# A change to a kernel

A Trainium2 kernel in Tile. Each change is traced through the code before it is run; then its result is given, and at the end why.

## The inputs

The reference program's inputs, by name, type and shape:

~~~text
L0_attn_u: float32 [2, 1024, 128]
L0_attn_W_in: float32 [772, 128]
L0_attn_conv_w: float32 [512, 4]
L0_attn_conv_b: float32 [512]
L0_attn_dt_bias: float32 [4]
L0_attn_A_log: float32 [4]
L0_attn_D: float32 [4]
L0_attn_norm_weight: float32 [256]
L0_attn_W_out: float32 [128, 256]
L0_ffn_w1: float32 [8, 128, 64]
L0_ffn_b1: float32 [8, 64]
L0_ffn_w2: float32 [8, 64, 128]
L0_ffn_b2: float32 [8, 128]
L0_ffn_centroids: float32 [8, 128]
L0_ffn_w_route: float32 [8, 128]
L1_attn_Wq: float32 [128, 128]
L1_attn_Wk: float32 [128, 128]
L1_attn_Wv: float32 [128, 128]
L1_attn_Wb: float32 [128]
L1_attn_ln_g: float32 [128]
L1_attn_ln_b: float32 [128]
L1_ffn_router_w: float32 [8, 128]
L1_ffn_experts_bias: float32 [8]
L1_ffn_w1: float32 [8, 128, 256]
L1_ffn_w3: float32 [8, 128, 256]
L1_ffn_w2: float32 [8, 256, 128]
L1_ffn_sw1: float32 [1, 128, 256]
L1_ffn_sw3: float32 [1, 128, 256]
L1_ffn_sw2: float32 [1, 256, 128]
L2_attn_ln_g: float32 [128]
L2_attn_ln_b: float32 [128]
L2_attn_w_qkv: float32 [128, 384]
L2_attn_b_qkv: float32 [384]
L2_attn_w_gate: float32 [128, 128]
L2_attn_b_gate: float32 [128]
L2_attn_w_proj: float32 [128, 128]
L2_attn_b_proj: float32 [128]
L2_ffn_norm1_w: float32 [128]
L2_ffn_Wq: float32 [128, 128]
L2_ffn_Wk: float32 [128, 32]
L2_ffn_Wv: float32 [128, 32]
L2_ffn_Wo: float32 [128, 128]
L2_ffn_norm2_w: float32 [128]
L2_ffn_router_w: float32 [128, 8]
L2_ffn_router_b: float32 [8]
L2_ffn_W1: float32 [8, 128, 512]
L2_ffn_b1: float32 [8, 512]
L2_ffn_W2: float32 [8, 128, 512]
L2_ffn_b2: float32 [8, 512]
L2_ffn_W3: float32 [8, 512, 128]
L2_ffn_b3: float32 [8, 128]
L3_attn_norm_w: float32 [128]
L3_attn_op_w: float32 [128, 128]
L3_attn_op_b: float32 [128]
L3_attn_f_in_w: float32 [514, 64]
L3_attn_f_conv_w: float32 [384, 4]
L3_attn_f_conv_b: float32 [384]
L3_attn_f_dt_bias: float32 [2]
L3_attn_f_A_log: float32 [2]
L3_attn_f_D: float32 [2]
L3_attn_f_gnorm_w: float32 [128]
L3_attn_f_outp_w: float32 [64, 128]
L3_attn_b_in_w: float32 [514, 64]
L3_attn_b_conv_w: float32 [384, 4]
L3_attn_b_conv_b: float32 [384]
L3_attn_b_dt_bias: float32 [2]
L3_attn_b_A_log: float32 [2]
L3_attn_b_D: float32 [2]
L3_attn_b_gnorm_w: float32 [128]
L3_attn_b_outp_w: float32 [64, 128]
L3_ffn_router_w: float32 [16, 128]
L3_ffn_router_bias: float32 [16]
L3_ffn_up_proj: float32 [16, 128, 64]
L3_ffn_gate_proj: float32 [16, 128, 64]
L3_ffn_down_proj: float32 [16, 64, 128]
L3_ffn_sh_gate: float32 [128, 128]
L3_ffn_sh_up: float32 [128, 128]
L3_ffn_sh_down: float32 [128, 128]
~~~

## The kernel

This version passes the check below. Parts that the changes do not touch are left out, as marked.

~~~python
from contextlib import ExitStack
import numpy as np
import concourse.bacc as bacc
import concourse.bass as bass
import concourse.tile as tile
from concourse import mybir
from concourse.bass_utils import run_bass_kernel_spmd
F32 = mybir.dt.float32
F32R = mybir.dt.float32r
AF = mybir.ActivationFunctionType
ALU = mybir.AluOpType
AX = mybir.AxisListType
PSUM = bass.MemoryType.PSUM
P = 128
NB, SEQ = 2, 1024
T = NB * SEQ
NT = T // P
TPB = SEQ // P
G = 4
NG = NT // G
BIG = 1e30
class Pack:
    def __init__(self):
        self.parts, self.at, self.n = [], {}, 0
    def add(self, name, a):
        a = np.asarray(a)
        rows, dims = a.shape[0], a.shape[1:]
        flat = np.zeros((P, int(np.prod(dims))), np.float32)
        flat[:rows] = a.reshape(rows, -1)
        self.at[name] = (rows, self.n, dims)
        self.parts.append(flat)
        self.n += flat.shape[1]
    def array(self):
        return np.ascontiguousarray(np.concatenate(self.parts, axis=1))
class View:
    def __init__(self, t, pack):
        self.t, self.at = t, pack.at
    def __getitem__(self, name):
        rows, off, dims = self.at[name]
        n = int(np.prod(dims))
        ap = self.t[:rows, off : off + n]
        if len(dims) == 2:
            ap = ap.rearrange("p (a b) -> p a b", b=dims[1])
        elif len(dims) == 3:
            ap = ap.rearrange("p (a b c) -> p a b c", b=dims[1], c=dims[2])
        return ap
def rows_to_all(v):
    v = np.asarray(v).reshape(-1)
    return np.broadcast_to(v, (P, v.shape[0]))
def per_channel(v, blocks):
    v = np.asarray(v)
    v = v.reshape((blocks, P) + v.shape[1:])
    return np.moveaxis(v, 0, 1)
# ... lines 54 to 69 left out
        same = row // (2 * b) == col // (2 * b)
# ... lines 71 to 79 left out
    half = P // 2
# ... lines 81 to 104 left out
def pack_l1(i):
    k = Pack()
    k.add("wq", i["L1_attn_Wq"])
    k.add("wkvb", np.concatenate([np.asarray(i["L1_attn_Wk"]), np.asarray(i["L1_attn_Wv"]), np.asarray(i["L1_attn_Wb"])[:, None]], 1))
    k.add("g", rows_to_all(i["L1_attn_ln_g"]))
    k.add("b", rows_to_all(i["L1_attn_ln_b"]))
    k.add("wr", np.asarray(i["L1_ffn_router_w"]).T)
    k.add("br", rows_to_all(i["L1_ffn_experts_bias"]))
    return k
# ... lines 114 to 157 left out
class Kern:
    def __init__(self, tc, c):
        self.tc, self.nc, self.c = tc, tc.nc, c
        self.turn = 0
    def copy(self, out, in_):
        self.turn += 1
        if self.turn % 2:
            self.nc.scalar.copy(out, in_)
        else:
            self.nc.vector.tensor_copy(out, in_)
    def mm(self, out, lhsT, rhs, start=True, stop=True):
        self.nc.tensor.matmul(out, lhsT=lhsT, rhs=rhs, start=start, stop=stop)
    def to_feature_major(self, ps, src, dst, g):
        pt = ps.tile([P, G, P], F32, name="tp", tag="ps")
        for j in range(G):
            self.nc.tensor.transpose(pt[:, j, :], src(g * G + j), self.c["ident"])
        self.copy(dst[:, g * G * P : (g + 1) * G * P], pt.rearrange("p a b -> p (a b)"))
    def rsqrt(self, out, in_, mul, eps):
        nc = self.nc
        nc.vector.tensor_scalar(out, in_, mul, eps, ALU.mult, ALU.add)
        nc.scalar.activation(out, out, AF.Sqrt)
        nc.vector.reciprocal(out, out)
    def moments(self, pool, src, n, eps, tag):
        nc = self.nc
        mv = pool.tile([P, n, 2], F32, name=tag + "mv", tag=tag + "mv")
        rs = pool.tile([P, n], F32, name=tag + "rs", tag=tag + "rs")
        for j in range(n):
            st = pool.tile([P, 6], F32, name=tag + "st", tag=tag + "st", bufs=4)
            nc.vector.bn_stats(st, src(j))
            nc.vector.bn_aggr(mv[:, j, :], st)
        self.rsqrt(rs, mv[:, :, 1], 1.0, eps)
        return mv, rs
    def normalise(self, pool, ps, x, xn, xT):
        for g in range(NG):
            mv, rs = self.moments(pool, lambda j: x[:, g * G + j, :], G, 1e-5, "ln")
            for j in range(G):
                i = g * G + j
                self.nc.vector.tensor_scalar(xn[:, i, :], x[:, i, :], mv[:, j, 0:1], rs[:, j : j + 1], ALU.subtract, ALU.mult)
            self.to_feature_major(ps, lambda i: xn[:, i, :], xT, g)
    def sumsq(self, pool, out, in_):
        junk = pool.tile([P, in_.free_size()], F32, name="junk", tag="junk", bufs=2)
        self.nc.scalar.activation(junk, in_, AF.Square, accum_out=out)
    def softplus(self, pool, out, x, shape):
        nc = self.nc
        t = lambda n: pool.tile(shape, F32, name="sp" + n, tag="sp" + n)
# ... lines 203 to 215 left out
    def top2(self, pool, lg, E):
# ... lines 217 to 220 left out
        for n in range(2):
            t = lambda s, w: pool.tile(w, F32, name=f"r{s}{n}", tag=f"r{s}{n}")
# ... lines 223 to 229 left out
            if n == 0:
                rest = pool.tile(big, F32, name="rrest", tag="rrest")
# ... lines 232 to 234 left out
    def top2_weights(self, pool, lg, E):
# ... lines 236 to 238 left out
        d = pool.tile([P, NT], F32, name="rd", tag="rd")
        w = pool.tile([P, NT], F32, name="rw", tag="rw")
        comb = pool.tile(big, F32, name="comb", tag="comb")
# ... lines 242 to 250 left out
    def logits(self, pool, ps, xT, w, bias, E):
        pl = ps.tile([P, NT, E], F32, name="plg", tag="ps")
        for i in range(NT):
            self.mm(pl[:, i, :], xT[:, i * P : (i + 1) * P], w)
        lg = pool.tile([P, NT, E], F32, name="lg", tag="lg")
        self.nc.vector.tensor_add(lg, pl, bias.unsqueeze(1).to_broadcast([P, NT, E]))
        return lg
    def expert_bias(self, pool, ps, comb, bias, acc, add):
        E = 8
        for g in range(NG):
            pt = ps.tile([P, G, P], F32, name="pct", tag="ps")
            for j in range(G):
                self.mm(pt[:E, j, :], comb[:, g * G + j, :], self.c["ident"])
            ct = pool.tile([E, G, P], F32, name="combT", tag="combT", bufs=2)
            self.copy(ct, pt[:E])
            pb = ps.tile([P, G, P], F32, name="pcb", tag="ps")
# ... lines 267 to 273 left out
    def add_scaled(self, acc, i, out, w):
        self.nc.vector.scalar_tensor_tensor(acc[:, i, :], out, w, acc[:, i, :], ALU.mult, ALU.add)
    def mamba(self, pool, ps, m):
        nc, c = self.nc, self.c
        H, back, xT, d = m["H"], m["back"], m["xT"], m["tag"]
        CX = 64 * H
        nx = CX // P
        nblk = nx + 2
        upto, after = (c["ge"], c["lt"]) if back else (c["le"], c["gt"])
        NH = NT * H
        sz = pool.tile([P, NT, CX], F32, name=d + "sz", tag=d + "sz")
        dtr = pool.tile([P, NT, H], F32, name=d + "dtr", tag=d + "dtr")
        for i in range(NT):
            pz = ps.tile([P, CX + H], F32, name="pz", tag="ps")
# ... lines 288 to 290 left out
        small = lambda n: pool.tile([P, NT, H], F32, name=d + n, tag=d + n)
        dt, dA = small("dt"), small("dA")
        self.softplus(pool, dt, dtr, [P, NT, H])
        na = pool.tile([P, H], F32, name=d + "na", tag=d + "na")
# ... lines 295 to 297 left out
        pc = ps.tile([P, 3, NH], F32, name="pc", tag="ps")
# ... lines 299 to 301 left out
        cA = pool.tile([P, NT, H], F32, name=d + "cA", tag=d + "cA")
        ex = pool.tile([P, 3, NT, H], F32, name=d + "ex", tag=d + "ex")
# ... lines 304 to 306 left out
        yd = pool.tile([P, NT, H], F32, name=d + "rv", tag=d + "rv")
        nc.vector.tensor_mul(yd, ex[:, 1], dt)
        for b in range(NB):
            xr = pool.tile([P, nblk, SEQ + 3], F32, name="xr", tag="xr")
            xs = pool.tile([P, nblk, SEQ], F32, name="xs", tag="xs")
# ... lines 312 to 314 left out
            for k in range(nblk):
                for h in range(SEQ // 512):
                    px = ps.tile([P, 512], F32, name="px", tag="ps")
# ... lines 318 to 326 left out
            for n, t in enumerate(order):
# ... lines 328 to 332 left out
                pt = ps.tile([P, nx + 1, P], F32, name="pt", tag="ps")
                for k in range(nx + 1):
                    nc.tensor.transpose(pt[:, k, :], xs[:, k, now], c["ident"])
                px = pt[:, :nx, :].rearrange("p a b -> p (a b)").rearrange("p (h q) -> p h q", q=64)
                xdt = pool.tile(wide, F32, name="xdt", tag="xdt", bufs=2)
                nc.vector.tensor_mul(xdt, px, col(dt))
                y = pool.tile(wide, F32, name="y", tag="y", bufs=2)
                nc.vector.tensor_mul(y, px, m["D"].unsqueeze(2).to_broadcast(wide))
                pcb = ps.tile([P, P], F32, name="pcb", tag="ps")
                self.mm(pcb, Bf, Cf)
                cb = pool.tile([P, P], F32, name="cbm", tag="cbm", bufs=2)
                nc.vector.tensor_mul(cb, pcb, upto)
                lay = [P, H, P]
                da = pool.tile(lay, F32, name="da", tag="da", bufs=2)
                nc.gpsimd.tensor_mul(da, upto.unsqueeze(1).to_broadcast(lay), dA[:, i, :].unsqueeze(2).to_broadcast(lay))
                pd = ps.tile(lay, F32, name="pd", tag="ps")
                self.mm(pd.rearrange("p a b -> p (a b)"), c["ones"], da.rearrange("p a b -> p (a b)"))
                M = pool.tile(lay, F32, name="M", tag="M", bufs=2)
# ... lines 351 to 354 left out
                py = ps.tile([P, 2, CX], F32, name="py", tag="ps")
# ... lines 356 to 358 left out
                if state is not None:
                    self.mm(py[:, 1, :], Cf, state.rearrange("p h q -> p (h q)"))
                    yi = pool.tile(wide, F32, name="yi", tag="yi", bufs=2)
                    nc.vector.tensor_mul(yi, py[:, 1, :].rearrange("p (h q) -> p h q", q=64), col(eA))
                    nc.gpsimd.tensor_add(y, y, yi)
                if n < TPB - 1:
                    Bt = pool.tile([P, P], F32, name="Bt", tag="Bt", bufs=2)
                    nc.scalar.copy(Bt, pt[:, nx, :])
                    xst = pool.tile(wide, F32, name="xst", tag="xst", bufs=2)
                    nc.vector.tensor_mul(xst, px, col(yd))
                    pst = ps.tile([P, CX], F32, name="pst", tag="ps")
                    self.mm(pst, Bt, xst.rearrange("p h q -> p (h q)"))
                    p3 = pst.rearrange("p (h q) -> p h q", q=64)
                    new = pool.tile(wide, F32, name="state", tag="state", bufs=3)
# ... lines 373 to 381 left out
    def project_out(self, pool, ps, i, y, nx, w, out):
        nc = self.nc
        pt = ps.tile([P, nx, P], F32, name="pyt", tag="ps")
        for k in range(nx):
            nc.tensor.transpose(pt[:, k, :], y[:, k * P : (k + 1) * P], self.c["ident"])
        yT = pool.tile([P, nx, P], F32, name="yT", tag="yT", bufs=2)
        self.copy(yT, pt)
        po = ps.tile([P, P], F32, name="pyo", tag="ps")
        for k in range(nx):
            self.mm(po, yT[:, k, :], w[:, k, :], k == 0, k == nx - 1)
        self.copy(out, po)
def grp(a, g):
    return a[:, g * G : (g + 1) * G, :]
def layer0(K, x, xn, xT, w):
    nc, tc, c = K.nc, K.tc, K.c
    with ExitStack() as es:
        pa = es.enter_context(tc.tile_pool(name="a0", bufs=1))
        pf = es.enter_context(tc.tile_pool(name="f0", bufs=1))
        sa = es.enter_context(tc.tile_pool(name="sa0", bufs=5, space=PSUM))
        sf = es.enter_context(tc.tile_pool(name="sf0", bufs=3, space=PSUM))
        K.normalise(pf, sf, x, xn, xT)
        s = pa.tile([P, NT, P], F32, name="s")
        ssq = pa.tile([P, NT], F32, name="ssq")
        wo = pa.tile([P, 2, P], F32, name="wo")
        for k in range(2):
            nc.vector.tensor_scalar_mul(wo[:, k, :], w["wo"][:, k, :], w["nw"][:, k : k + 1])
        def out(i, y):
            K.sumsq(pa, ssq[:, i : i + 1], y)
            K.project_out(pa, sa, i, y, 2, wo, s[:, i, :])
        K.mamba(pa, sa, dict(H=4, back=False, xT=xT, tag="m", wz=w["wz"], wx=w["wx"], cw=w["cw"], cb=w["cb"], dt_bias=w["dt_bias"], A_log=w["A_log"], D=w["D"], out=out))
        K.rsqrt(ssq, ssq, 1.0 / 256, 1e-5)
        cs = pf.tile([8, 1], F32, name="cs")
        cn = pf.tile([8, P], F32, name="cn")
# ... lines 415 to 419 left out
        pcn = sf.tile([P, 8], F32, name="pcn", tag="ps")
        K.mm(pcn, cn, c["ident"][:8, :8])
        wr = pf.tile([P, 16], F32, name="wr")
        nc.vector.tensor_copy(wr[:, :8], pcn)
        nc.vector.tensor_copy(wr[:, 8:], w["wr"])
        rn = pf.tile([P, NT], F32, name="rn")
# ... lines 426 to 430 left out
        pl = sf.tile([P, NT, 16], F32, name="pl", tag="ps")
# ... lines 432 to 434 left out
        lg = pf.tile(big, F32, name="lg")
        nc.vector.tensor_mul(lg, pl[:, :, :8], rn.unsqueeze(2).to_broadcast(big))
        nc.vector.tensor_add(lg, lg, pl[:, :, 8:])
        (m1, _), (m2, _) = K.top2(pf, lg, 8)
        keep = pf.tile(big, F32, name="keep")
        gates = pf.tile(big, F32, name="gates")
# ... lines 441 to 444 left out
        gs = pf.tile([P, NT], F32, name="gs")
# ... lines 446 to 448 left out
        acc = pf.tile([P, NT, P], F32, name="acc")
        K.expert_bias(pf, sf, gates, w["b2"], acc, None)
        for g in range(NG):
            hT = pf.tile([P, 4, 512], F32, name="hT", bufs=2)
            for k in range(4):
                ph = sf.tile([P, 512], F32, name="ph", tag="ps")
                K.mm(ph, w["w1"][:, k * P : (k + 1) * P], xT[:, g * 512 : (g + 1) * 512])
                nc.scalar.activation(hT[:, k, :], ph, AF.Gelu, bias=w["b1"][:, k : k + 1])
            for j in range(G):
                i = g * G + j
                po = [sf.tile([P, 4, P], F32, name="po", tag="ps") for _ in range(2)]
# ... lines 460 to 471 left out
def layer1(K, x, xn, xT, w, inp):
    nc, tc, c = K.nc, K.tc, K.c
    four = [P, G, P]
    with ExitStack() as es:
        pa = es.enter_context(tc.tile_pool(name="a1", bufs=1))
        pg = es.enter_context(tc.tile_pool(name="g1", bufs=1))
        pf = es.enter_context(tc.tile_pool(name="f1", bufs=1))
        sa = es.enter_context(tc.tile_pool(name="sa1", bufs=4, space=PSUM))
        sf = es.enter_context(tc.tile_pool(name="sf1", bufs=4, space=PSUM))
        K.normalise(pf, sf, x, xn, xT)
        big = lambda n: pa.tile([P, NT, P], F32, name=n)
        kn, qT, WT, TV, AT, o = big("kn"), big("qT"), big("WT"), big("TV"), big("AT"), big("o")
        for g in range(NG):
            tmp = lambda n, bufs=1: pg.tile(four, F32, name=n, tag=n, bufs=bufs)
            flat = lambda a: a.rearrange("p a b -> p (a b)")
            kr, vb, kb = tmp("kr"), tmp("vb"), tmp("kb")
            beta = pg.tile([P, G], F32, name="beta", bufs=2)
            kk = pg.tile([P, G], F32, name="kk", bufs=2)
            for j in range(G):
                i = g * G + j
                pk = sa.tile([P, 257], F32, name="pk", tag="ps")
# ... lines 493 to 506 left out
            pq = sa.tile([P, 512], F32, name="pq", tag="ps")
# ... lines 508 to 510 left out
            for src, dst in ((kg, kT), (kb, kbT)):
                pt = sa.tile(four, F32, name="pkt", tag="ps")
                for j in range(G):
                    nc.tensor.transpose(pt[:, j, :], src[:, j, :], c["ident"])
                K.copy(dst, pt)
            LT = tmp("LT")
            pl = sa.tile(four, F32, name="pLT", tag="ps")
# ... lines 518 to 520 left out
            pl = sa.tile(four, F32, name="pAT", tag="ps")
# ... lines 522 to 525 left out
            for lv in range(7):
# ... lines 527 to 529 left out
                if lv == 0:
                    nc.vector.tensor_sub(TTn, c["ident"].unsqueeze(1).to_broadcast(four), Lm)
                    pt = sa.tile(four, F32, name="pT0", tag="ps")
                    for j in range(G):
                        nc.tensor.transpose(pt[:, j, :], TTn[:, j, :], c["ident"])
                    Tm = tmp("T", 2)
                    K.copy(Tm, pt)
                    TT = TTn
                    continue
                pu = sa.tile(four, F32, name="pU", tag="ps")
                for j in range(G):
                    K.mm(pu[:, j, :], Lm[:, j, :], Tm[:, j, :])
                U = tmp("U", 2)
                K.copy(U, pu)
                pt = sa.tile(four, F32, name="pTT", tag="ps")
# ... lines 545 to 547 left out
                if lv < 6:
                    pt = sa.tile(four, F32, name="pT", tag="ps")
# ... lines 550 to 554 left out
                TT = TTn
            pt = sa.tile(four, F32, name="pW", tag="ps")
# ... lines 557 to 559 left out
            pt = sa.tile(four, F32, name="pTV", tag="ps")
# ... lines 561 to 563 left out
        S = [None] * NB
        for t in range(TPB):
            for b in range(NB):
                i = b * TPB + t
                po = sa.tile([P, P], F32, name="pO", tag="ps")
                if t == 0:
                    u = TV[:, i, :]
                else:
                    pw = sa.tile([P, P], F32, name="pWS", tag="ps")
                    K.mm(pw, WT[:, i, :], S[b])
                    u = pg.tile([P, P], F32, name="u", tag="u", bufs=4)
# ... lines 575 to 578 left out
                if t < TPB - 1:
                    psn = sa.tile([P, P], F32, name="pS", tag="ps")
                    K.mm(psn, kn[:, i, :], u)
                    Sn = pg.tile([P, P], F32, name="S", tag="S", bufs=4)
# ... lines 583 to 595 left out
        acc = pf.tile([P, NT, P], F32, name="acc")
        for e in range(-1, 8):
            w1, w3, w2 = (inp[n][e] if e >= 0 else inp["s" + n][0] for n in ("w1", "w3", "w2"))
            t13 = pf.tile([P, 2, 256], F32, name="t13", bufs=3)
            t2 = pf.tile([P, 2, P], F32, name="t2", bufs=3)
# ... lines 601 to 603 left out
            for g in range(NG):
                rhs = xT[:, g * 512 : (g + 1) * 512]
                hT = pf.tile([P, 2, 512], F32, name="hT", bufs=2)
                for k in range(2):
                    pgt = sf.tile([P, 512], F32, name="pgt", tag="ps")
                    put = sf.tile([P, 512], F32, name="put", tag="ps")
                    K.mm(pgt, t13[:, 0, k * P : (k + 1) * P], rhs)
                    K.mm(put, t13[:, 1, k * P : (k + 1) * P], rhs)
                    sg = pf.tile([P, 512], F32, name="sg", bufs=2)
                    nc.scalar.activation(sg, pgt, AF.Silu)
                    nc.vector.tensor_mul(hT[:, k, :], sg, put)
                po = sf.tile(four, F32, name="po", tag="ps")
# ... lines 616 to 627 left out
def layer2(K, x, xn, xT, w, inp):
    nc, tc, c = K.nc, K.tc, K.c
    four = [P, G, P]
    flat = lambda a: a.rearrange("p a b -> p (a b)")
    with ExitStack() as es:
        keep = es.enter_context(tc.tile_pool(name="k2", bufs=1))
        s = keep.tile([P, NT, P], F32, name="s")
        h = keep.tile([P, NT, P], F32, name="h")
        with ExitStack() as e1:
            pa = e1.enter_context(tc.tile_pool(name="a2", bufs=1))
            pf = e1.enter_context(tc.tile_pool(name="f2", bufs=1))
            sm = e1.enter_context(tc.tile_pool(name="sm2", bufs=2, space=PSUM))
            sf = e1.enter_context(tc.tile_pool(name="sf2", bufs=3, space=PSUM))
            so = e1.enter_context(tc.tile_pool(name="so2", bufs=1, space=PSUM))
            K.normalise(pf, sf, x, xn, xT)
            linear_attention(K, pa, sf, xn, xT, w, s)
            softmax_attention(K, pf, sf, sm, so, xn, w, h)
        with ExitStack() as e2:
            pf = e2.enter_context(tc.tile_pool(name="m2", bufs=1))
            sf = e2.enter_context(tc.tile_pool(name="sm2", bufs=8, space=PSUM))
            hT = pf.tile([P, T], F32, name="hnT")
            rs = pf.tile([P, NT], F32, name="rs")
            for g in range(NG):
# ... lines 651 to 653 left out
                hn = pf.tile(four, F32, name="hn", bufs=2)
# ... lines 655 to 659 left out
            acc = pf.tile([P, NT, P], F32, name="acc")
            K.expert_bias(pf, sf, comb, w["b3"], acc, h)
            for e in range(8):
                t1 = pf.tile([P, 512], F32, name="t1", bufs=3)
                t2 = pf.tile([P, 512], F32, name="t2", bufs=3)
                t3 = pf.tile([P, 4, P], F32, name="t3", bufs=3)
# ... lines 666 to 668 left out
                for g in range(NG):
                    rhs = hT[:, g * 512 : (g + 1) * 512]
                    hh = pf.tile([P, 4, 512], F32, name="hh", bufs=2)
                    for k in range(4):
                        at = slice(e * 4 + k, e * 4 + k + 1)
                        p1 = sf.tile([P, 512], F32, name="p1", tag="ps")
                        p2 = sf.tile([P, 512], F32, name="p2", tag="ps")
                        K.mm(p1, t1[:, k * P : (k + 1) * P], rhs)
                        K.mm(p2, t2[:, k * P : (k + 1) * P], rhs)
                        sg = pf.tile([P, 512], F32, name="sg", bufs=3)
                        nc.scalar.activation(sg, p1, AF.Silu, bias=w["b1"][:, at])
                        nc.vector.scalar_tensor_tensor(hh[:, k, :], p2, w["b2"][:, at], sg, ALU.add, ALU.mult)
                    po = sf.tile(four, F32, name="po", tag="ps")
# ... lines 682 to 690 left out
def linear_attention(K, pa, sa, xn, xT, w, s):
    nc, c = K.nc, K.c
    four = [P, G, P]
    run = None
    for g in range(NG):
        two = lambda n, shape, bufs=1: pa.tile(shape, F32, name=n, tag=n, bufs=bufs)
# ... lines 697 to 702 left out
        pt = sa.tile(four, F32, name="pxl", tag="ps")
        for j in range(G):
            nc.tensor.transpose(pt[:, j, :], xl[:, j, :], c["ident"])
# ... lines 706 to 709 left out
        for j in range(G):
            i = g * G + j
            pq = sa.tile([P, 512], F32, name="pqg", tag="ps")
# ... lines 713 to 724 left out
        ao = two("ao", four)
        for j in range(G):
# ... lines 727 to 731 left out
            kv = pa.tile([P, 1152], F32, name="kv", tag="kv", bufs=3)
# ... lines 733 to 735 left out
            prod = pa.tile([P, 144, 8], F32, name="prod", tag="prod", bufs=2)
            for a, b in ((0, 512), (512, 1024), (1024, 1152)):
                pc = sa.tile([P, 512], F32, name="pcum", tag="ps")[:, : b - a]
# ... lines 739 to 748 left out
            elif i % TPB < TPB - 1:
                new = pa.tile([P, 1152], F32, name="run", tag="run", bufs=2)
                nc.gpsimd.tensor_add(new, run, kv)
                run = new
            nd = pa.tile([P, 144], F32, name="nd", tag="nd", bufs=2)
# ... lines 754 to 757 left out
        pt = sa.tile(four, F32, name="pao", tag="ps")
        for j in range(G):
            nc.tensor.transpose(pt[:, j, :], ao[:, j, :], c["ident"])
        aT = two("aT", four)
        K.copy(aT, pt)
        pp = sa.tile(four, F32, name="pproj", tag="ps")
# ... lines 764 to 766 left out
def softmax_attention(K, pf, sf, sm, so, xn, w, h):
    nc, c = K.nc, K.c
    four = [P, G, P]
    scale = float(np.float32(1.0) / np.sqrt(np.float32(8.0)))
    ident = pf.tile([P, P], F32R, name="identR")
    nc.vector.tensor_copy(ident, c["ident"])
    ones = pf.tile([P, P], F32R, name="onesR")
    nc.vector.tensor_copy(ones, c["ones"])
    nge = pf.tile([P, P], F32R, name="ngeR")
    nc.vector.tensor_copy(nge, c["nge"])
    nle = pf.tile(four, F32R, name="nleR")
    nc.vector.tensor_copy(nle, c["nle"].unsqueeze(1).to_broadcast(four))
    mp = [pf.tile(four, F32R, name=f"mp{n}") for n in range(2)]
    for t in mp:
        nc.vector.memset(t.bitcast(F32), 0.0)
    def parts(dst, src, low):
        high = pf.tile([P, 512], F32R, name="high", tag="high", bufs=2)
        nc.scalar.copy(high, src)
        nc.vector.scalar_tensor_tensor(dst, high.bitcast(F32), low, src, ALU.mult, ALU.add)
    def scores(qT, kT, sb):
        now = slice(sb * P, (sb + 1) * P)
        W = (sb + 1) * P
        chunks = [(a, min(512, W - a)) for a in range(0, W, 512)]
        mx = pf.tile([P, len(chunks), 4, 4], F32, name=f"mx{len(chunks)}", bufs=2)
        for j in range(4):
            for n, (a, m) in enumerate(chunks):
                for half in range(2):
                    pm = sm.tile([P, 2, 512], F32, name="pm", tag="pm")
                    for r in range(2):
                        g = 2 * half + r
                        rows = slice(32 * g, 32 * g + 32)
                        K.mm(pm[:, r, :m], qT[rows, j, now], kT[rows, a : a + m], True, a + m < W)
                    if a + m == W:
                        for r in range(2):
                            K.mm(pm[:, r, m - P : m], ident, nge, False, True)
                    nc.vector.tensor_reduce(mx[:, n, j, 2 * half : 2 * half + 2], pm[:, :, :m], AX.X, ALU.max)
        top = mx[:, 0]
        if len(chunks) > 1:
            top = pf.tile([P, 4, 4], F32, name="top", bufs=2)
            nc.vector.tensor_max(top, mx[:, 0], mx[:, 1])
        m = mp[sb % 2].rearrange("p j (g r) -> p j g r", r=32)
        nc.vector.tensor_scalar_mul(m[:, :, :, 0], top, -1.0)
        nc.vector.scalar_tensor_tensor(m[:, :, :, 1], top, -1.0, m[:, :, :, 0].bitcast(F32), ALU.mult, ALU.subtract)
        pt = sf.tile(four, F32, name="pmt", tag="ps")
        for j in range(4):
            K.mm(pt[:, j, :], mp[sb % 2][:, j, :], ident)
        mT = pf.tile(four, F32R, name="mT", bufs=2)
        nc.scalar.copy(mT, pt)
        return mT
    for b in range(NB):
        xrT = pf.tile([P, SEQ], F32, name="xrT")
        rs = pf.tile([P, TPB], F32, name="ars")
        for g in range(TPB // G):
# ... lines 820 to 824 left out
            xw = pf.tile(four, F32, name="xw", bufs=2)
# ... lines 826 to 831 left out
            xr = pf.tile(four, F32, name="xr", bufs=2)
            t2 = pf.tile([P, G, 64], F32, name="t2", bufs=2)
            t3 = pf.tile([P, G, 64], F32, name="t3", bufs=2)
# ... lines 835 to 840 left out
            K.to_feature_major(sf, lambda i: xr[:, i % G, :], xrT, g)
        qT = pf.tile([P, 4, SEQ], F32R, name="qT")
        kT = pf.tile([P, SEQ], F32R, name="kT")
        va = pf.tile([P, TPB, 4, 32], F32, name="va")
        nc.gpsimd.memset(va, 0.0)
        nc.gpsimd.memset(va[:, :, :, 8], 1.0)
        for g in range(TPB // G):
            cols = slice(g * 512, (g + 1) * 512)
            pk = sf.tile([P, 512], F32, name="pk", tag="ps")
            K.mm(pk, w["wk"], xrT[:, cols])
            parts(kT[:, cols], pk, c["klow"])
            for j in range(4):
                pq = sf.tile([P, 512], F32, name="pq", tag="ps")
                K.mm(pq, w["wq"][:, j, :], xrT[:, cols])
                parts(qT[:, j, cols], pq, c["qlow"])
            pv = sf.tile([P, G, 32], F32, name="pv", tag="ps")
# ... lines 857 to 860 left out
        for sb in range(TPB):
            i = b * TPB + sb
            now = slice(sb * P, (sb + 1) * P)
            mT = scores(qT, kT, sb)
            po = so.tile([P, 4, P], F32, name="pat", tag="pat")
            behind = None
            for tb in range(sb + 2):
                ahead = []
                for g in range(4) if tb <= sb else ():
                    rows, two = slice(32 * g, 32 * g + 32), slice(32 * g, 32 * g + 2)
                    psc = sf.tile(four, F32, name="psc", tag="ps")
                    K.mm(psc, kT[rows, tb * P : (tb + 1) * P], qT[rows, :, now], True, False)
                    K.mm(psc, ones[two, :], mT[two, :, :], False, tb < sb)
                    if tb == sb:
                        K.mm(psc, ident, nle, False, True)
                    pr = pf.tile(four, F32, name="pr", bufs=6)
                    nc.scalar.activation(pr, psc, AF.Exp, scale=scale)
                    ahead.append(pr)
                for g, pr in enumerate(behind or ()):
                    K.mm(po[32 * g : 32 * g + 32], va[:, tb - 1, g, :], pr, tb == 1, tb == sb + 1)
                behind = ahead
            ao = pf.tile(four, F32, name="ao", bufs=2)
            nc.scalar.copy(ao, po)
            pt = sf.tile(four, F32, name="pat2", tag="ps")
            for j in range(4):
                nc.tensor.transpose(pt[:, j, :], ao[:, j, :], c["ident"])
            hv = pt.rearrange("p j (g r) -> p g j r", r=32)
            rec = pf.tile([P, 4, 4], F32, name="rec", bufs=2)
            nc.vector.reciprocal(rec, hv[:, :, :, 8])
            at = pf.tile([P, P], F32, name="at", bufs=2)
            nc.vector.tensor_mul(at.rearrange("p (g j d) -> p g j d", j=4, d=8), hv[:, :, :, :8], rec.unsqueeze(3).to_broadcast([P, 4, 4, 8]))
            pt = sf.tile([P, P], F32, name="patT", tag="ps")
            nc.tensor.transpose(pt, at, c["ident"])
            aT = pf.tile([P, P], F32, name="aT", bufs=2)
            nc.scalar.copy(aT, pt)
            ph = sf.tile([P, P], F32, name="pho", tag="ps")
            K.mm(ph, aT, w["wo"])
            nc.vector.tensor_add(h[:, i, :], ph, xn[:, i, :])
def layer3(K, x, xn, xT, w, inp, out):
    nc, tc, c = K.nc, K.tc, K.c
    four = [P, G, P]
    with ExitStack() as es:
        pa = es.enter_context(tc.tile_pool(name="a3", bufs=1))
        pf = es.enter_context(tc.tile_pool(name="f3", bufs=1))
        sa = es.enter_context(tc.tile_pool(name="sa3", bufs=4, space=PSUM))
        sf = es.enter_context(tc.tile_pool(name="sf3", bufs=4, space=PSUM))
        gate = pf.tile([P, 9, P], F32, name="gate")
        up = pf.tile([P, 9, P], F32, name="up")
        down = pf.tile([P, 9, P], F32, name="down")
# ... lines 910 to 915 left out
        xrT = pa.tile([P, T], F32, name="xrT")
        rs = pa.tile([P, NT], F32, name="ars")
        for g in range(NG):
# ... lines 919 to 922 left out
            xw = pa.tile(four, F32, name="xw")
# ... lines 924 to 928 left out
        for n, d in enumerate("fb"):
            rows = slice(64 * n, 64 * n + 64)
            pw = sa.tile([P, P], F32, name="pwo", tag="ps")
            K.mm(pw, w["outp"][rows, :], w["opT"][rows, :])
            wo = pa.tile([P, 1, P], F32, name=d + "wo")
            nc.vector.tensor_scalar_mul(wo[:, 0, :], pw, w[d + "nw"])
            s = pa.tile([P, NT, P], F32, name=d + "s")
            ssq = pa.tile([P, NT], F32, name=d + "ssq")
            def done(i, y, s=s, ssq=ssq, wo=wo):
                K.sumsq(pa, ssq[:, i : i + 1], y)
                K.project_out(pa, sa, i, y, 1, wo, s[:, i, :])
# ... lines 940 to 949 left out
        acc = pf.tile([P, NT, P], F32, name="acc")
        for g in range(NG):
            rhs = xT[:, g * 512 : (g + 1) * 512]
            hT = pf.tile([P, 9, 512], F32, name="hT")
            for k in range(9):
                pgt = sf.tile([P, 512], F32, name="pgt", tag="ps")
                put = sf.tile([P, 512], F32, name="put", tag="ps")
                K.mm(pgt, gate[:, k, :], rhs)
                K.mm(put, up[:, k, :], rhs)
                sg = pf.tile([P, 512], F32, name="sg", bufs=2)
                nc.scalar.activation(sg, pgt, AF.Silu)
                nc.vector.tensor_mul(hT[:, k, :], sg, put)
            po = sf.tile(four, F32, name="psh", tag="ps")
# ... lines 963 to 965 left out
            for j in range(G):
                i = g * G + j
                for k0 in (0, 4):
                    po = [sf.tile([P, 4, P], F32, name="po", tag="ps") for _ in range(2)]
# ... lines 970 to 982 left out
def build(tc, io, packs):
    nc = tc.nc
    with ExitStack() as ctx:
        pool = ctx.enter_context(tc.tile_pool(name="const", bufs=1))
        x = pool.tile([P, NT, P], F32, name="x")
        src = io["x"].rearrange("b (t p) d -> p (b t) d", p=P)
        for g in range(NG):
            nc.sync.dma_start(grp(x, g), src[:, g * G : (g + 1) * G, :])
        xn = pool.tile([P, NT, P], F32, name="xn")
        xT = pool.tile([P, T], F32, name="xT")
        def load(into, n):
            t = into.tile([P, packs[n].n], F32, name="w_" + n)
            nc.scalar.dma_start(t, io[n])
            return View(t, packs[n])
        K = Kern(tc, load(pool, "c"))
        with tc.tile_pool(name="const0", bufs=1) as pool0:
# ... lines 999 to 1004 left out
def kernel(**inputs):
# ... lines 1006 to 1013 left out
    io = {n: nc.dram_tensor(f"in_{n}", a.shape, F32, kind="ExternalInput").ap() for n, a in arrays.items()}
    io["out"] = nc.dram_tensor("out", (NB, SEQ, P), F32, kind="ExternalOutput").ap()
# ... lines 1016 to 1020 left out
~~~

## The check

Each version is built for the chip and then run in the instruction-level simulator with its race detector on. The run must end, and the outputs must be finite and agree with the reference within bounds. A version can fail by a data race, a semaphore race, a deadlock, NaN or inf, wrong values, a read of memory that it has not written, or a refusal by the build. The simulator fills memory that was never written with NaN and refuses most reads of bytes that still belong to an earlier tile. Tile gives a tile its slot at its first write; tiles of one tag take their slots in the order in which the code first writes them, while other ready work may be reordered; a deadlock over slots is found when the kernel is built.

## Change 1, to the kernel above

~~~diff
--- before.py
+++ after.py
@@ -634,17 +634,19 @@
         s = keep.tile([P, NT, P], F32, name="s")
         h = keep.tile([P, NT, P], F32, name="h")
         with ExitStack() as e1:
-            pa = e1.enter_context(tc.tile_pool(name="a2", bufs=1))
             pf = e1.enter_context(tc.tile_pool(name="f2", bufs=1))
             sm = e1.enter_context(tc.tile_pool(name="sm2", bufs=2, space=PSUM))
-            sf = e1.enter_context(tc.tile_pool(name="sf2", bufs=3, space=PSUM))
+            sc = e1.enter_context(tc.tile_pool(name="sc2", bufs=3, space=PSUM))
             so = e1.enter_context(tc.tile_pool(name="so2", bufs=1, space=PSUM))
-            K.normalise(pf, sf, x, xn, xT)
-            linear_attention(K, pa, sf, xn, xT, w, s)
-            softmax_attention(K, pf, sf, sm, so, xn, w, h)
+            K.normalise(pf, sc, x, xn, xT)
+            with tc.manual_schedule(engines={mybir.EngineType.PE}):
+                softmax_attention(K, pf, sm, sc, so, xn, w, h)
         with ExitStack() as e2:
+            pa = e2.enter_context(tc.tile_pool(name="a2", bufs=1))
             pf = e2.enter_context(tc.tile_pool(name="m2", bufs=1))
-            sf = e2.enter_context(tc.tile_pool(name="sm2", bufs=8, space=PSUM))
+            sa = e2.enter_context(tc.tile_pool(name="sa2", bufs=3, space=PSUM))
+            sf = e2.enter_context(tc.tile_pool(name="sf2", bufs=5, space=PSUM))
+            linear_attention(K, pa, sa, xn, xT, w, s)
             hT = pf.tile([P, T], F32, name="hnT")
             rs = pf.tile([P, NT], F32, name="rs")
             for g in range(NG):
@@ -764,56 +766,19 @@
         for j in range(G):
             K.mm(pp[:, j, :], aT[:, j, :], w["wp"])
         nc.vector.tensor_add(grp(s, g), pp, w["bp"].unsqueeze(1).to_broadcast(four))
-def softmax_attention(K, pf, sf, sm, so, xn, w, h):
-    nc, c = K.nc, K.c
-    four = [P, G, P]
-    scale = float(np.float32(1.0) / np.sqrt(np.float32(8.0)))
-    ident = pf.tile([P, P], F32R, name="identR")
-    nc.vector.tensor_copy(ident, c["ident"])
-    ones = pf.tile([P, P], F32R, name="onesR")
-    nc.vector.tensor_copy(ones, c["ones"])
-    nge = pf.tile([P, P], F32R, name="ngeR")
-    nc.vector.tensor_copy(nge, c["nge"])
-    nle = pf.tile(four, F32R, name="nleR")
-    nc.vector.tensor_copy(nle, c["nle"].unsqueeze(1).to_broadcast(four))
-    mp = [pf.tile(four, F32R, name=f"mp{n}") for n in range(2)]
-    for t in mp:
-        nc.vector.memset(t.bitcast(F32), 0.0)
-    def parts(dst, src, low):
-        high = pf.tile([P, 512], F32R, name="high", tag="high", bufs=2)
-        nc.scalar.copy(high, src)
-        nc.vector.scalar_tensor_tensor(dst, high.bitcast(F32), low, src, ALU.mult, ALU.add)
-    def scores(qT, kT, sb):
-        now = slice(sb * P, (sb + 1) * P)
-        W = (sb + 1) * P
-        chunks = [(a, min(512, W - a)) for a in range(0, W, 512)]
-        mx = pf.tile([P, len(chunks), 4, 4], F32, name=f"mx{len(chunks)}", bufs=2)
-        for j in range(4):
-            for n, (a, m) in enumerate(chunks):
-                for half in range(2):
-                    pm = sm.tile([P, 2, 512], F32, name="pm", tag="pm")
-                    for r in range(2):
-                        g = 2 * half + r
-                        rows = slice(32 * g, 32 * g + 32)
-                        K.mm(pm[:, r, :m], qT[rows, j, now], kT[rows, a : a + m], True, a + m < W)
-                    if a + m == W:
-                        for r in range(2):
-                            K.mm(pm[:, r, m - P : m], ident, nge, False, True)
-                    nc.vector.tensor_reduce(mx[:, n, j, 2 * half : 2 * half + 2], pm[:, :, :m], AX.X, ALU.max)
-        top = mx[:, 0]
-        if len(chunks) > 1:
-            top = pf.tile([P, 4, 4], F32, name="top", bufs=2)
-            nc.vector.tensor_max(top, mx[:, 0], mx[:, 1])
-        m = mp[sb % 2].rearrange("p j (g r) -> p j g r", r=32)
-        nc.vector.tensor_scalar_mul(m[:, :, :, 0], top, -1.0)
-        nc.vector.scalar_tensor_tensor(m[:, :, :, 1], top, -1.0, m[:, :, :, 0].bitcast(F32), ALU.mult, ALU.subtract)
-        pt = sf.tile(four, F32, name="pmt", tag="ps")
-        for j in range(4):
-            K.mm(pt[:, j, :], mp[sb % 2][:, j, :], ident)
-        mT = pf.tile(four, F32R, name="mT", bufs=2)
-        nc.scalar.copy(mT, pt)
-        return mT
-    for b in range(NB):
+class Attention:
+    def __init__(self, K, pf, sm, sc, so, xn, w, h, shared, b):
+        self.K, self.pf, self.sm, self.sc, self.so, self.xn, self.w, self.h, self.b = K, pf, sm, sc, so, xn, w, h, b
+        self.ident, self.ones, self.nge, self.nle, self.mp = shared
+        self.mT = {}
+    def parts(self, dst, src, low):
+        high = self.pf.tile([P, 512], F32R, name="high", tag="high", bufs=2)
+        self.K.nc.scalar.copy(high, src)
+        self.K.nc.vector.scalar_tensor_tensor(dst, high.bitcast(F32), low, src, ALU.mult, ALU.add)
+    def prepare(self):
+        K, pf, sc, xn, w, b = self.K, self.pf, self.sc, self.xn, self.w, self.b
+        nc, c = K.nc, K.c
+        four = [P, G, P]
         xrT = pf.tile([P, SEQ], F32, name="xrT")
         rs = pf.tile([P, TPB], F32, name="ars")
         for g in range(TPB // G):
@@ -838,64 +803,193 @@
             nc.gpsimd.tensor_mul(xr[:, :, 64:], xe, sin)
             nc.gpsimd.tensor_mul(t3, xo, cos)
             nc.gpsimd.tensor_add(xr[:, :, 64:], xr[:, :, 64:], t3)
-            K.to_feature_major(sf, lambda i: xr[:, i % G, :], xrT, g)
-        qT = pf.tile([P, 4, SEQ], F32R, name="qT")
-        kT = pf.tile([P, SEQ], F32R, name="kT")
-        va = pf.tile([P, TPB, 4, 32], F32, name="va")
+            K.to_feature_major(sc, lambda i: xr[:, i % G, :], xrT, g)
+        self.qT = qT = pf.tile([P, 4, SEQ], F32R, name="qT", bufs=2)
+        self.kT = kT = pf.tile([P, SEQ], F32R, name="kT", bufs=2)
+        self.va = va = pf.tile([P, TPB, 4, 32], F32, name="va", bufs=2)
         nc.gpsimd.memset(va, 0.0)
         nc.gpsimd.memset(va[:, :, :, 8], 1.0)
         for g in range(TPB // G):
             cols = slice(g * 512, (g + 1) * 512)
-            pk = sf.tile([P, 512], F32, name="pk", tag="ps")
+            pk = sc.tile([P, 512], F32, name="pk", tag="ps")
             K.mm(pk, w["wk"], xrT[:, cols])
-            parts(kT[:, cols], pk, c["klow"])
+            self.parts(kT[:, cols], pk, c["klow"])
             for j in range(4):
-                pq = sf.tile([P, 512], F32, name="pq", tag="ps")
+                pq = sc.tile([P, 512], F32, name="pq", tag="ps")
                 K.mm(pq, w["wq"][:, j, :], xrT[:, cols])
-                parts(qT[:, j, cols], pq, c["qlow"])
-            pv = sf.tile([P, G, 32], F32, name="pv", tag="ps")
+                self.parts(qT[:, j, cols], pq, c["qlow"])
+            pv = sc.tile([P, G, 32], F32, name="pv", tag="ps")
             for j in range(G):
                 i = g * G + j
                 K.mm(pv[:, j, :], xrT[:, i * P : (i + 1) * P], w["wv"])
             nc.vector.tensor_copy(va[:, g * G : (g + 1) * G, :, :8], pv.rearrange("p t (g d) -> p t g d", d=8))
+    @staticmethod
+    def chunks(sb):
+        return [(a, min(512, sb * P - a)) for a in range(0, sb * P, 512)]
+    @staticmethod
+    def heads(m):
+        return min(4, 1 << (512 // m).bit_length() - 1)
+    def maxima(self, sb):
+        K, pf, sm, sc, qT, kT = self.K, self.pf, self.sm, self.sc, self.qT, self.kT
+        nc = K.nc
+        four = [P, G, P]
+        now = slice(sb * P, (sb + 1) * P)
+        chunks = self.chunks(sb)
+        mx = pf.tile([P, 1 + len(chunks), 4, 4], F32, name=f"mx{len(chunks)}", bufs=2)
+        for half in range(2):
+            pm = sm.tile([P, 2, 4, P], F32, name="pmd", tag="pm")
+            for r in range(2):
+                K.mm(pm[:, r], self.ident, self.nge, True, False)
+            for j in range(4):
+                for r in range(2):
+                    rows = slice(64 * half + 32 * r, 64 * half + 32 * r + 32)
+                    K.mm(pm[:, r, j, :], qT[rows, j, now], kT[rows, now], False, j == 3)
+            nc.vector.tensor_reduce(mx[:, 0, 2 * half : 2 * half + 2, :], pm, AX.X, ALU.max)
+            yield
+        for n, (a, m) in enumerate(chunks):
+            for half in range(2):
+                k = self.heads(m)
+                for j0 in range(0, 4, k):
+                    pm = sm.tile([P, 2, 512], F32, name="pm", tag="pm")
+                    for j in range(k):
+                        for r in range(2):
+                            rows = slice(64 * half + 32 * r, 64 * half + 32 * r + 32)
+                            K.mm(pm[:, r, j * m : (j + 1) * m], qT[rows, j0 + j, now], kT[rows, a : a + m])
+                    nc.vector.tensor_reduce(mx[:, n + 1, 2 * half : 2 * half + 2, j0 : j0 + k], pm[:, :, : k * m].rearrange("p r (j m) -> p r j m", m=m), AX.X, ALU.max)
+                    yield
+        top = mx[:, 0]
+        for n in range(len(chunks)):
+            new = pf.tile([P, 4, 4], F32, name="top", bufs=2)
+            nc.vector.tensor_max(new, top, mx[:, n + 1])
+            top = new
+        top = top.rearrange("p g j -> p j g")
+        mp = self.mp[sb % 2]
+        m = mp.rearrange("p j (g r) -> p j g r", r=32)
+        nc.vector.tensor_scalar_mul(m[:, :, :, 0], top, -1.0)
+        nc.vector.scalar_tensor_tensor(m[:, :, :, 1], top, -1.0, m[:, :, :, 0].bitcast(F32), ALU.mult, ALU.subtract)
+        yield
+        pt = sc.tile(four, F32, name="pmt", tag="ps")
+        for j in range(4):
+            K.mm(pt[:, j, :], mp[:, j, :], self.ident)
+        self.mT[sb] = pf.tile(four, F32R, name="mT", bufs=8)
+        nc.scalar.copy(self.mT[sb], pt)
+    def weights(self, sb, tb, gs, fill=None):
+        K, pf, sc, qT, kT = self.K, self.pf, self.sc, self.qT, self.kT
+        nc = K.nc
+        four = [P, G, P]
+        scale = float(np.float32(1.0) / np.sqrt(np.float32(8.0)))
+        now = slice(sb * P, (sb + 1) * P)
+        psc = {g: sc.tile(four, F32, name="psc", tag="ps") for g in gs}
+        if tb == sb:
+            for g in gs:
+                K.mm(psc[g], self.ident, self.nle, True, False)
+        for g in gs:
+            rows = slice(32 * g, 32 * g + 32)
+            K.mm(psc[g], kT[rows, tb * P : (tb + 1) * P], qT[rows, :, now], tb < sb, False)
+        if fill:
+            next(fill, None)
+        for g in gs:
+            two = slice(32 * g, 32 * g + 2)
+            K.mm(psc[g], self.ones[two, :], self.mT[sb][two, :, :], False, True)
+        out = []
+        for g in gs:
+            pr = pf.tile(four, F32, name="pr", bufs=10)
+            nc.scalar.activation(pr, psc[g], AF.Exp, scale=scale)
+            out.append(pr)
+        return out
+    def values(self, po, sb, tb, prs):
+        for g, pr in enumerate(prs):
+            self.K.mm(po[32 * g : 32 * g + 32], self.va[:, tb, g, :], pr, tb == 0, tb == sb)
+    def close(self, sb, po):
+        K, pf, sc, w = self.K, self.pf, self.sc, self.w
+        nc, c = K.nc, K.c
+        i = self.b * TPB + sb
+        four = [P, G, P]
+        ao = pf.tile(four, F32, name="ao", bufs=2)
+        nc.vector.tensor_copy(ao, po)
+        yield
+        pt = sc.tile(four, F32, name="pat2", tag="ps")
+        for j in range(4):
+            nc.tensor.transpose(pt[:, j, :], ao[:, j, :], c["ident"])
+        hv = pt.rearrange("p j (g r) -> p g j r", r=32)
+        rec = pf.tile([P, 4, 4], F32, name="rec", bufs=2)
+        nc.vector.reciprocal(rec, hv[:, :, :, 8])
+        at = pf.tile([P, P], F32, name="at", bufs=2)
+        nc.vector.tensor_mul(at.rearrange("p (g j d) -> p g j d", j=4, d=8), hv[:, :, :, :8], rec.unsqueeze(3).to_broadcast([P, 4, 4, 8]))
+        yield
+        pt = sc.tile([P, P], F32, name="patT", tag="ps")
+        nc.tensor.transpose(pt, at, c["ident"])
+        aT = pf.tile([P, P], F32, name="aT", bufs=2)
+        nc.scalar.copy(aT, pt)
+        yield
+        ph = sc.tile([P, P], F32, name="pho", tag="ps")
+        K.mm(ph, aT, w["wo"])
+        nc.vector.tensor_add(self.h[:, i, :], ph, self.xn[:, i, :])
+def softmax_attention(K, pf, sm, sc, so, xn, w, h):
+    nc, c = K.nc, K.c
+    four = [P, G, P]
+    ident = pf.tile([P, P], F32R, name="identR")
+    nc.vector.tensor_copy(ident, c["ident"])
+    ones = pf.tile([P, P], F32R, name="onesR")
+    nc.vector.tensor_copy(ones, c["ones"])
+    nge = pf.tile(four, F32R, name="ngeR")
+    nc.vector.tensor_copy(nge, c["nge"].unsqueeze(1).to_broadcast(four))
+    nle = pf.tile(four, F32R, name="nleR")
+    nc.vector.tensor_copy(nle, c["nle"].unsqueeze(1).to_broadcast(four))
+    mp = [pf.tile(four, F32R, name=f"mp{n}") for n in range(2)]
+    for t in mp:
+        nc.vector.memset(t.bitcast(F32), 0.0)
+    seqs = [Attention(K, pf, sm, sc, so, xn, w, h, (ident, ones, nge, nle, mp), b) for b in range(NB)]
+    def all_maxima():
+        for b in range(NB):
+            for sb in range(TPB):
+                yield from seqs[b].maxima(sb)
+    count = lambda sb: 3 + sum(8 // Attention.heads(m) for _, m in Attention.chunks(sb))
+    fill = all_maxima()
+    seqs[0].prepare()
+    steps = [(b, sb, tb) for b in range(NB) for sb in range(TPB) for tb in range(sb + 1)]
+    need, total = [], 0
+    for b in range(NB):
         for sb in range(TPB):
-            i = b * TPB + sb
-            now = slice(sb * P, (sb + 1) * P)
-            mT = scores(qT, kT, sb)
+            total += count(sb)
+            need.append((36 * b + sb * (sb + 1) // 2, total))
+    done = 0
+    closing = iter(())
+    behind = None
+    def advance(n):
+        nonlocal done
+        for _ in range(n):
+            next(fill, None)
+            done += 1
+    advance(need[2][1] + 1)
+    for s, (b, sb, tb) in enumerate(steps):
+        if (b, sb, tb) == (0, 6, 0):
+            seqs[1].prepare()
+        A = seqs[b]
+        want = max((-(-(t + 1 - done) // max(1, at - 2 - s)) for at, t in need if at - 2 > s), default=0)
+        late = max((t + 1 - done for at, t in need if at - 2 <= s), default=0)
+        n = max(want, late, 0)
+        if tb == 0:
             po = so.tile([P, 4, P], F32, name="pat", tag="pat")
-            behind = None
-            for tb in range(sb + 2):
-                ahead = []
-                for g in range(4) if tb <= sb else ():
-                    rows, two = slice(32 * g, 32 * g + 32), slice(32 * g, 32 * g + 2)
-                    psc = sf.tile(four, F32, name="psc", tag="ps")
-                    K.mm(psc, kT[rows, tb * P : (tb + 1) * P], qT[rows, :, now], True, False)
-                    K.mm(psc, ones[two, :], mT[two, :, :], False, tb < sb)
-                    if tb == sb:
-                        K.mm(psc, ident, nle, False, True)
-                    pr = pf.tile(four, F32, name="pr", bufs=6)
-                    nc.scalar.activation(pr, psc, AF.Exp, scale=scale)
-                    ahead.append(pr)
-                for g, pr in enumerate(behind or ()):
-                    K.mm(po[32 * g : 32 * g + 32], va[:, tb - 1, g, :], pr, tb == 1, tb == sb + 1)
-                behind = ahead
-            ao = pf.tile(four, F32, name="ao", bufs=2)
-            nc.scalar.copy(ao, po)
-            pt = sf.tile(four, F32, name="pat2", tag="ps")
-            for j in range(4):
-                nc.tensor.transpose(pt[:, j, :], ao[:, j, :], c["ident"])
-            hv = pt.rearrange("p j (g r) -> p g j r", r=32)
-            rec = pf.tile([P, 4, 4], F32, name="rec", bufs=2)
-            nc.vector.reciprocal(rec, hv[:, :, :, 8])
-            at = pf.tile([P, P], F32, name="at", bufs=2)
-            nc.vector.tensor_mul(at.rearrange("p (g j d) -> p g j d", j=4, d=8), hv[:, :, :, :8], rec.unsqueeze(3).to_broadcast([P, 4, 4, 8]))
-            pt = sf.tile([P, P], F32, name="patT", tag="ps")
-            nc.tensor.transpose(pt, at, c["ident"])
-            aT = pf.tile([P, P], F32, name="aT", bufs=2)
-            nc.scalar.copy(aT, pt)
-            ph = sf.tile([P, P], F32, name="pho", tag="ps")
-            K.mm(ph, aT, w["wo"])
-            nc.vector.tensor_add(h[:, i, :], ph, xn[:, i, :])
+        prs = A.weights(sb, tb, (0, 1))
+        advance(min(n, 1))
+        prs += A.weights(sb, tb, (2,))
+        if behind:
+            behind()
+        prs += A.weights(sb, tb, (3,))
+        advance(n - 1)
+        next(closing, None)
+        def behind(A=A, po=po, sb=sb, tb=tb, prs=prs):
+            nonlocal closing
+            A.values(po, sb, tb, prs)
+            if tb == sb:
+                for _ in closing:
+                    pass
+                closing = A.close(sb, po)
+                next(closing)
+    behind()
+    for _ in closing:
+        pass
 def layer3(K, x, xn, xT, w, inp, out):
     nc, tc, c = K.nc, K.tc, K.c
     four = [P, G, P]
~~~

### Trace

1. Hunks in order.
   - layer2: pool a2 and `linear_attention` move from e1 to e2. e1's PSUM pools become sm2 (2), sc2 (3), so2 (1); e2's become sa2 (3), sf2 (5). Attention runs under `tc.manual_schedule(engines={mybir.EngineType.PE})`.
   - `softmax_attention` is split into class `Attention`. `prepare` gives qT, kT and va `bufs=2`.
   - `maxima` becomes a generator: the diagonal block is separate, mx gains a row, and mT has 8 slots.
   - `weights` gives pr 10 slots and puts the mask first. `values` and `close` follow; `close` copies po on VectorE.
   - A driver holds `fill`, `need`, `advance`, `behind` and `closing`.

2. PSUM banks. pm is [P,2,4,P] or [P,2,512] F32, 4096 bytes, two banks, so sm2 takes 4. sc2 takes 3 and so2 takes 1, total 8. In e2, 3+5=8. The call `softmax_attention(K, pf, sm, sc, so, xn, w, h)` matches the new parameter order. It fits exactly.

3. SBUF. Per partition, growth in f2 is qT +16 KiB, kT +4, va +4, pr +8, mT +12, nge +1.5, about 46 KiB. Leaving e1 with a2 are kv 13.5, prod 9, run 9, plus xl, ao, aT and others, a comparable amount. f2's printed tiles come to about 120 KiB; x, xn, xT, s and h add 40. Weight packs are partly left out, so no exact total can be formed, but nothing printed approaches 208 KiB. e2 holds a2 beside hnT, acc, t1 to t3, hh and sg, also moderate.

4. Does `linear_attention` still find its inputs? It reads xn, xT and w, which live in outer pools, and `normalise` wrote xn and xT in e1. It writes s in `keep`. No printed attention line writes xn or xT. Its first printed position in e2 precedes the hidden merge lines, so s is written before use.

5. Counting the generator. `1 << (512 // m).bit_length() - 1` parses as 1 << (bl-1): m=128 gives 4, 256 gives 2, 384 and 512 give 1. Chunks for sb=0..7: none; 128; 256; 384; 512; 512+128; 512+256; 512+384. Yields per sb are 2 diagonal, 8/k per chunk, and 1 after mp: 3,5,7,11,11,13,15,19. `count` gives the same. Running totals are 3,8,15,26,37,50,65,84 for b=0 and 87,92,99,110,121,134,149,168 for b=1. The pmt matmuls and mT come on the next resume, hence the `t + 1` targets.

6. Is `self.mT[sb]` present when `weights` asks for it? Start: `advance(16)` completes sb 0, 1, 2. The `at` values are 0,1,3,6,10,15,21,28,36,37,39,42,46,51,57,64. At s=0, at=6 wants ceil(11/4)=3. Three per step gives done=28 after s=3 (27 needed by s=4), 40 after s=7 (38), 52 after s=11 (51), 67 after s=16 (66). For at=28, 85 is reached at s=22. The end: 103 after s=28, then 2 per step reaches 169 at s=61, before step 64. The `late` term would fill any gap at at-2. Every key exists.

7. Can the generator enter batch 1 before `seqs[1].prepare()`? That needs resume number 85. Steps 0..20 add 3 each: 16+63=79. prepare runs at step 21, where (0,6,0) sits. Five resumes of margin, so `self.qT` exists.

8. mT slots. At s=28 done is 100 going in, so b0 sb7 and b1 sb0..2 are live, four of 8. Tile #15 needs #7, last read at s=35, long past. mp alternates on sb%2; a new write follows the pmt matmuls of two rows before, already earlier in TensorE order.

9. Deadlock with TensorE in fixed order. sc tiles are all first written by TensorE, hence in code order. `weights(..., (0, 1))` opens two of three slots before either finishes; both close with ones matmuls before any other sc tile, since `fill` is never passed. Exp needs a pr slot: tile 4s+2 needs tile 4s-8, of step s-2, whose `values` ran in step s-1. pmt, pat2, patT and pho are released by ScalarE or VectorE reads that depend only on earlier matmuls. Even pat2, with two VectorE readers, needs no later matmul.

10. The single po bank. For sb=0, `behind` runs in step 1 after group 2: values, then `closing = A.close(...)` and `next(closing)` emit the ao copy. The po of sb=1 is first written in step 2's `behind`. TensorE waits for that copy, whose ao slot (2) is still unused. At step 3 `for _ in closing` drains sb=0's remaining stage before the next close. The last row drains after the loop, so every h row is written. pm: VectorE reduces each before two pm tiles later; mx and top, with 2 slots, are released by VectorE itself.

11. Accumulation bits. Diagonal pm: `K.mm(pm[:, r], ident, nge, True, False)` starts all 512 columns of bank r, and the four j matmuls add onto them. The Trainium skill states that a start clears the bits of the whole bank and quadrants; no second start follows here. Other chunks start per j in one bank, yet each column is written once, and cleared bits leave data intact. psc: the start is the ident mask when tb==sb, otherwise the score. po starts at tb==0 per quadrant, separate regions.

12. Row tiles. The Trainium skill says different row tiles must not access one bank at once. In maxima, r picks both the bank and the 32 rows, so a bank sees one row tile plus the full-height ident, which shares its rows. In psc, score and ones use the same row group 32g. No pair of disjoint row tiles meets in a bank.

13. Layout. mx is now (chunk, g, j): the reduce of [P,2,4,P] gives [P,2,4] at `2 * half`, and `"p g j -> p j g"` restores m's order. Chunks end at sb*P and the diagonal covers the rest. k*m never exceeds 512. The max remains over the same keys, so the exponent shift is unchanged.

14. Remaining operands. F32R tiles nge and nle are made by VectorE copies; close reads po in PSUM from VectorE, which is legal. b1's prepare rewrites the single xrT only after b0's projections; qT, kT and va take second slots while b0 is still read. Lines of prepare between the printed ones are left out, and `manual_schedule` itself is not shown; no verdict rests on them.

15. Weighing. No fault was met. The riskiest new access is `self.mT[sb]` and batch 1's qT through the run-ahead generator, closed by done=79<85 at step 21 and by `late`. Second is the three-slot sc pool under fixed TensorE order, closed by step 9. The forecast is a pass, with residual doubt over the unseen scheduler call and hidden lines.

Verdict before the run: it passes the check (chance of passing: 77 in 100).

### Result

The version passed the check. It also gave the right result on a Trainium2 chip.

## Why change 1 passed

A near version deadlocked:

~~~text
DeadlockException: Deadlock detected!
Tile mT_6086 (needed by I-6087, InstTensorCopy from kernel.py::875) is waiting for a slot of tag 'mT' (without tag= or offset=, a tile's tag is its name) of pool 'f2' (bufs=3); all of that tag's slots are held by mT_5805, mT_5867, mT_5974.
Tile psc_6309 (needed by I-6311, InstMatmult from kernel.py::169) is waiting for a slot of tag 'ps' of pool 'sc2' (bufs=3); all of that tag's slots are held by pmt_6081, pmt_6288, psc_6308.
If the tiles on a line above must be live at the same time, raise bufs= for their tag or give some of them another tag.
  line 1110, in kernel: with tile.TileContext(nc) as tc:
~~~

From that version to this one:

~~~diff
--- before.py
+++ after.py
@@ -872,5 +872,5 @@
         for j in range(4):
             K.mm(pt[:, j, :], mp[:, j, :], self.ident)
-        self.mT[sb] = pf.tile(four, F32R, name="mT", bufs=3)
+        self.mT[sb] = pf.tile(four, F32R, name="mT", bufs=8)
         nc.scalar.copy(self.mT[sb], pt)
     def weights(self, sb, tb, gs, fill=None):
~~~

The riskiest place is the run-ahead of `maxima` under `manual_schedule` for the TensorE. Each row's pmt leaves PSUM only when `nc.scalar.copy(self.mT[sb], pt)` gets an mT slot, and an mT slot is freed only by that row's last ones matmul in `weights`, later in the same fixed TensorE order.

Counting `advance`, the copies for batch 1's sb 0, 1, 2 and 3 fall due at resumes 88, 93, 100 and 111, in steps 23, 25, 27 and 32. Batch 0's sb 7 runs in steps 28 to 35. So five mT tiles are live from the end of step 32, and `bufs=8` holds them.

With `bufs=3`, the message shows mT_6086 without a slot and pmt_6081 and pmt_6288 holding two of the three `sc2` slots. psc_6308 takes the third and psc_6309 waits. By the counts, mT_6086 is likely batch 1's sb 2, the holders likely batch 0's sb 7 and batch 1's sb 0 and 1, and the psc pair likely step 33's. sb 7 needs that pair to finish before its mT is freed.

The rule on slots comes from the message; the counts come from the code.

The trace in hindsight. The forecast was right. Step 8 decided it, with steps 6 and 9. Recounted: totals 84 and 168, 79 done at step 21, 103 after step 28 and 169 at step 61 all agree.

Step 8's "four of 8" holds for step 28, but the peak is five, at the end of step 32, and it did not join mT slots to the pmt tiles of `sc2`. Step 9's release claim for pmt needs that join: the near version breaks there.

Steps 3 and 14 rested partly on left-out lines and on an unseen scheduler call. The result settles those doubts for this version, and the separate chip run gave the right result.

To carry over. When a generator runs ahead under a fixed TensorE order, count at each step how many of its result tiles are live against `bufs`, since a blocked copy also keeps its PSUM tile and can starve the matmuls that would free the slot.
